# A change to a kernel

A Trainium2 kernel in raw Bass. Each change is traced through the code before it is run; then its result is given, and at the end why.

## The inputs

The reference program's inputs, by name, type and shape:

~~~text
x: float32 [6250, 256]
src: int32 [100000]
dst: int32 [100000]
L0_gnn_W: float32 [512, 256]
L0_gnn_b: float32 [256]
L0_mix_t: float32 [4]
L0_mix_w_qkv: float32 [256, 384]
L0_mix_mem_kv: float32 [2, 4, 32, 4]
L0_mix_w_out: float32 [128, 256]
L0_mix_b_out: float32 [256]
L0_mix_g_out: float32 [256]
L0_mix_g_pre: float32 [256]
L0_ffn_Wr: float32 [256, 8]
L0_ffn_br: float32 [8]
L0_ffn_ln_g: float32 [8, 256]
L0_ffn_ln_b: float32 [8, 256]
L0_ffn_W1: float32 [8, 256, 1024]
L0_ffn_b1: float32 [8, 1024]
L0_ffn_W2: float32 [8, 1024, 256]
L0_ffn_b2: float32 [8, 256]
~~~

## The kernel

This version passes the check below. Parts that the changes do not touch are left out, as marked.

~~~python
from contextlib import ExitStack
import concourse.bass as bass
from concourse import mybir
F32 = mybir.dt.float32
BF16 = mybir.dt.bfloat16
F32R = mybir.dt.float32r
I32 = mybir.dt.int32
U32 = mybir.dt.uint32
ALU = mybir.AluOpType
ACT = mybir.ActivationFunctionType
AX = mybir.AxisListType.X
ds = bass.ds
P = 128
N = 6250
D = 256
DC = D // P
NT = (N + P - 1) // P
TAIL = N - (NT - 1) * P
EDGES = 100000
EROWS = 784
EFULL, EREST = EDGES // P, EDGES % P
EJ, EP = 7, EROWS // 7
NOWHERE = 1 << 20
STEPS_J = 7
STEP_BLOCK = 8
S_GROUP = 4
BLOCKS = (EFULL + 1 + (NT - 1) + STEP_BLOCK - 1) // STEP_BLOCK
RT = 6
ACCW = D + 2
# ... lines 30 to 32 left out
SPLITS = 4
KVW = 2 * HID + 2
EXPERTS, HIDDEN = 8, 1024
# ... lines 36 to 38 left out
PAYW = 266
W_AT, ID_AT = D, D + EXPERTS
MOE_TILES = 106
OUT_ROWS = NT * P + P
EPS_LN = 1e-5
# ... lines 44 to 48 left out
    def after(self, ins):
        self.count = self.count + 1
        ins.then_inc(self.sem, 1)
        self.eng.wait_ge(self.sem, self.count)
def until(eng, sem, value):
    if isinstance(value, int) and value <= 0:
        return
    eng.wait_ge(sem, value)
def stand_alone(eng, passed):
    eng.sem_inc(passed, 1)
def repeat(eng, links, body, first, end):
    start = links.count if links else 0
    body(first)
    if end - first <= 1:
        return
    per = (links.count - start) if links else 0
    with eng.Fori(first + 1, end) as i:
        if links:
            links.count = start + (i - first) * per if per else start
        body(i)
    if links:
        links.count = start + (end - first) * per
# ... lines 71 to 81 left out
def build_program(nc, x, src, dst, gnn_W, gnn_b, w_qkv, mem_kv, w_out, b_out, g_out, g_pre,
                  Wr, br, ln_g, ln_b, W1, b1, W2, b2, out):
    ctx = ExitStack()
    with ctx:
# ... lines 86 to 110 left out
        def lend(stage, n):
            at = taken[stage]
            taken[stage] += n
            if stage != "a":
                assert at + n <= EXPERTS * HC * D - LATE
                return w2s[:, LATE + at:LATE + at + n]
            if at + n <= LATE:
                return w2s[:, at:at + n]
            at = max(at, LATE)
            taken[stage] = at + n
            at += NT * KVW - LATE
            assert at + n <= EXPERTS * DC * HIDDEN
            return w1s[:, at:at + n]
# ... lines 124 to 149 left out
        acc, acc_r = shared("acc", [P, NT + 1, ACCW])
        acc_flat = acc[:, :, :].rearrange("p t w -> p (t w)")
        edge_tabs, edge_tabs_r = shared("edge_tabs", [P, 2 * P * STEPS_J])
        srcT, dstT = edge_tabs[:, 0:P * STEPS_J].bitcast(I32), edge_tabs[:, P * STEPS_J:2 * P * STEPS_J]
        G = sb("G", [P, STEP_BLOCK, ACCW])
        S, S_r = shared("S", [P, 2, S_GROUP, P])
# ... lines 156 to 159 left out
        G_flat = G[:, :, :].rearrange("p k w -> p (k w)")
# ... lines 161 to 173 left out
        ident = sb("ident", [P, P])
        iota = sb("iota", [P, P])
        before = sb("before", [P, P], BF16)
# ... lines 177 to 180 left out
        rdeg = sb("rdeg", [P, NT])
# ... lines 182 to 184 left out
        Wr_s = sb("Wr_s", [P, DC, EXPERTS])
# ... lines 186 to 200 left out
        bg_bc, bo_bc, go_bc, M2, sB = (lend("b", D) for _ in range(5))
        drow_flat = lend("b", P * STEPS_J)[0:1, :]
        acc_at = drow_flat.bitcast(I32)
        cmpb = lend("b", 14 * 32).bitcast(BF16).rearrange("p (j d) -> p j d", j=14)
# ... lines 205 to 214 stand in the diff
            assert moe_at[0] <= (NT + 1) * ACCW
            return flat[:, moe_at[0] - n:moe_at[0]]
        xe = [inacc(PAYW) for _ in range(2)]
        xeT = [inacc(D) for _ in range(2)]
# ... lines 219 to 223 left out
        w2l = [inacc(HC * D, acc_r_flat) for _ in range(2)]
        hhi = [inacc(HIDDEN, acc_r_flat) for _ in range(2)]
        hlo = [S_r[:, :, :, :].rearrange("p a b n -> p (a b n)"), edge_tabs_r[:, 0:HIDDEN]]
# ... lines 227 to 233 stand in the diff
        pm = tiny(1)
        gpre = tiny(DC)
        svals = tiny(STEPS_J)
# ... lines 237 to 240 left out
        idcol = tiny(NT)
# ... lines 242 to 273 left out
        def tiny3(*shape):
            n = 1
            for k in shape:
                n *= k
            k = 0 if used3[0] + n <= D else 1
            used3[k] += n
# ... lines 280 to 290 stand in the diff
        oh1, oh2, wv, wt, rk, pp = (small4[:, k * RT * EXPERTS:(k + 1) * RT * EXPERTS].rearrange("p (t e) -> p t e", e=EXPERTS)
                                    for k in range(6))
        picked = sb("picked", [P, RT, EXPERTS], BF16)
        dcnt = sb("dcnt", [P, EXPERTS])
        bank = [ctx.enter_context(nc.psum_tensor(f"bank{i}", [P, 512], F32)) for i in range(8)]
        names = """consts_pool consts_dve weights_in neigh_in dve_links act_links sort_links edges_written edges_in
            unsorted_mm unsorted_ready edges_kept row_in row_hot row_rank row_pos row_out bases_mm edges_in_again
            sd_ready rstd_ready sel_ready
            cmp_ready counts_ready ecol_ready step_rows_out drow_in steps_in stepsf_ready stepT_ready tables_ready
            s_built p_ready acc_done idx_ready waits_passed
            xa_in kv_mm kv_act kv_dve kmaxT km_ready kmaxrowT kmaxrow_ready mk_exp ek_sub ek_exp ctx_mm
# ... lines 302 to 318 stand in the diff
        s_t = s_d.rearrange("t p d -> p t d")
        bu_t = bu_d.rearrange("t p d -> p t d")
        out_t = out.rearrange("(t p) d -> p t d", p=P)
        def units(body_iter, eng, links):
            repeat(eng, links, body_iter, 0, UN)
        def load_w2(eng, first, end, done):
            for e in range(first, end):
                eng.dma_start(w2s_r[:, e * HC * D:(e + 1) * HC * D].bitcast(F32R), w2hi_d[e]).then_inc(done, 16)
# ... lines 327 to 333 left out
        def _(sp):
# ... lines 335 to 341 left out
            sp.dma_start(x_all[0:TAIL, NT - 1, :], x[(NT - 1) * P:N, :]).then_inc(pair["x_in"][0], 16)
# ... lines 343 to 346 left out
            def store_unit(i, h, t0, nt):
                sp.wait_ge(pair["s_ready"][h], i + 1)
                sp.dma_start(s_t[:, ds(t0, nt), :], ss[h][:, 0:nt, :]).then_inc(pair["s_out"][h], 16)
                sp.wait_ge(pair["xnT_ready"][h], i + 1)
                sp.dma_start(xnT_t[:, ds(t0, nt), :], xnT[h][:, 0:nt, :]).then_inc(pair["xnT_out"][h], 16)
            def store_z(i, h, t0, nt):
                sp.wait_ge(pair["z_ready"][h], i + 1)
                sp.dma_start(z_t[:, ds(t0, nt), :], zs[h][:, 0:nt, :]).then_inc(pair["z_out"][h], 16)
# ... lines 355 to 394 left out
            def store_split(e, q, n):
                sp.wait_ge(s["w2_split"], n + 1)
                for to, frm in ((w2hi_d, w2hi), (w2lo_d, w2lo)):
                    sp.dma_start(to[ds(e, 1), :, q * QW:(q + 1) * QW].rearrange("o p n -> (o p) n"), frm).then_inc(s["w2_out"], 16)
# ... lines 399 to 414 left out
            store_split(EXPERTS - 1, SPLITS - 1, EXPERTS * SPLITS - 1)
            repeat(sp, None, io_b, SPLIT_END + 1, NT - 1)
            io_b(NT - 1, last=True)
            store_b(NT - 1)
# ... lines 419 to 447 stand in the diff
                until(sp, pair["xeT_ready"][h], i)
                sp.dma_start(xe[h][:, :], bucket_d[ds(r, P), :]).then_inc(pair["xe_in"][h], 16)
# ... lines 450 to 459 left out
        def _(pool):
# ... lines 461 to 470 left out
            iota_f(idcol, [[P, NT]], 0, 1).then_inc(s["consts_pool"], 1)
            pool.memset(acc_flat, 0.0).then_inc(s["consts_pool"], 1)
            def add_unit(i, h, t0, nt):
                pool.wait_ge(pair["xn_ready"][h], i + 1)
                until(pool, pair["s_out"][h], 16 * i)
                pool.tensor_tensor(ss[h][:, 0:nt, :], x_all[:, ds(t0, nt), :], xn[h][:, 0:nt, :], ALU.add).then_inc(pair["s_ready"][h], 1)
# ... lines 477 to 479 left out
            def sort_places():
                pool.wait_ge(s["unsorted_ready"], 2)
                with pool.If(pool.value_load(flag[0:1, 0:1], min_val=0, max_val=1) > 0):
                    def place(row):
                        pool.wait_ge(s["row_pos"], row + 1)
                        stand_alone(pool, s["waits_passed"])
                        for k in range(2):
                            pool.indirect_dma_start(out=edges_d.rearrange("r k (e o) -> (r k e) o", o=1),
                                                    out_offset=bass.IndirectOffsetOnAxis(ap=at_i[:, k:k + 1], axis=0),
                                                    in_=edge[:, k:k + 1], in_offset=None).then_inc(s["row_out"], 16)
                    repeat(pool, None, place, 0, EROWS)
                    pool.wait_ge(s["row_out"], 32 * EROWS)
            def step_rows():
                pool.wait_ge(s["ecol_ready"], 1)
                for j in range(STEPS_J):
                    pool.indirect_dma_start(out=steps_e[:, j].rearrange("p k e -> p (k e)"), out_offset=None,
                                            in_=edges_d.rearrange("r k e -> r (k e)"),
                                            in_offset=bass.IndirectOffsetOnAxis(ap=ecol_i[:, j:j + 1], axis=0)
# ... lines 498 to 507 left out
            def copy_idx(b, half):
                pool.tensor_copy(idx[half], srcT[:, ds(STEP_BLOCK * b, STEP_BLOCK)]).then_inc(s["idx_ready"], 1)
            def gather_block(b, half, turn, last=False):
                pool.wait_ge(s["idx_ready"], b + 1)
                for k in range(STEP_BLOCK):
# ... lines 513 to 520 left out
                    pool.indirect_dma_start(out=G_half[half][:, k, 0:D], out_offset=None, in_=z_d[:, :],
                                            in_offset=bass.IndirectOffsetOnAxis(ap=idx[half][:, k:k + 1], axis=0)
                                            ).then_inc(g_in[half][k // S_GROUP], 16)
# ... lines 524 to 529 left out
            gather_block(2, 0, 1)
            with pool.Fori(1, BLOCKS // 2 - 1) as i:
# ... lines 532 to 561 stand in the diff
                if not isinstance(i, int) or i > 0:
                    pool.wait_ge(pair["y_mm"][h], i)
# ... lines 564 to 568 left out
            def add_y(i, h):
# ... lines 570 to 572 left out
                pool.indirect_dma_start(out=out[:, :], out_offset=bass.IndirectOffsetOnAxis(ap=nid[h], axis=0),
                                        in_=ys[h], in_offset=None, compute_op=ALU.add).then_inc(pair["y_add"][h], 16)
# ... lines 575 to 582 left out
        def _(act):
# ... lines 584 to 600 left out
            def unit_sd(i, h, t0, nt):
                act.wait_ge(pair["var_ready"][h], i + 1)
                sd = mean_rstd[:, 1, ds(t0, nt)]
                act.activation(sd, sd, ACT.Sqrt).then_inc(pair["ln_sd"][h], 1)
            def copy_xnT(i, h, nt):
# ... lines 606 to 611 left out
                act.activation(xnT[h][:, 0:n, :], bank[2 * h][:, 0:n * D].rearrange("p (t d) -> p t d", d=D),
                               ACT.Copy).then_inc(pair["xnT_ready"][h], 1)
# ... lines 614 to 661 left out
            act.activation(r16[:, :], t49, ACT.Sqrt).then_inc(s["sd_ready"], 1)
            def kv(t):
                act.wait_ge(s["kv_mm"], t + 1)
                act.activation(kv_all[:, ds(t, 1), 0:2 * HID].rearrange("p o w -> p (o w)"), bank[4][:, 0:2 * HID], ACT.Copy,
                               scale=r16[:, ds(t, 1)]).then_inc(s["kv_act"], 1)
# ... lines 667 to 671 left out
            def exp_k(g, nt=8, rows=P):
                act.wait_ge(s["ek_sub"], g + 1)
                act.activation(ek[0:rows, 0:nt, :], ek[0:rows, 0:nt, :], ACT.Exp).then_inc(s["ek_exp"], 1)
# ... lines 675 to 679 left out
            def norm_o(t):
                act.wait_ge(s["o_evac"], t + 1)
                L.after(act.activation(sqj, o_s, ACT.Square, accum_out=ssB))
                act.activation(nrmB, ssB, ACT.Sqrt).then_inc(s["o_nrm"], 1)
            def copy_qT(t):
                act.wait_ge(s["qT_mm"], t + 1)
                until(act, s["o_mm"], t)
                act.activation(qT_s, bank[6][:, 0:P], ACT.Copy).then_inc(s["qT_sb"], 1)
# ... lines 688 to 691 left out
            def mix_and_fold(t):
# ... lines 693 to 697 left out
                act.activation(w, w, ACT.Copy, scale=lng[:, ds(j, 1)]).then_inc(s["fold_done"], 1)
            exp_q(0)
            copy_qT(0)
            repeat(act, L, mix, 1, 24)
            repeat(act, L, mix_and_fold, 24, 40)
            repeat(act, L, mix, 40, NT)
# ... lines 704 to 710 stand in the diff
                for tt in range(nt):
# ... lines 712 to 747 stand in the diff
                        act.wait_ge(pair["h_mm"][h], 2 * i + c // 4 + 1)
                    if c == 0:
                        until(act, pair["y_mm"][h], i)
                    a = act.activation(hT[h][:, c * P:(c + 1) * P], bank[2 * h + c // 4][:, (c % 4) * P:(c % 4 + 1) * P], ACT.Gelu,
                                       bias=b1c[h][:, c:c + 1])
# ... lines 753 to 759 left out
        def _(dve):
# ... lines 761 to 776 left out
            dve.tensor_scalar(ident[:, :], iota[:, :], pcol, None, ALU.is_equal).then_inc(s["consts_dve"], 1)
# ... lines 778 to 781 left out
            def stats(i, h, t0, nt):
# ... lines 783 to 792 left out
                dve.tensor_scalar(mean_rstd[:, 1, ds(t0, nt)], mv6[:, 0:nt, 1], EPS_LN, None, ALU.add).then_inc(pair["var_ready"][h], 1)
# ... lines 794 to 955 left out
            def walk(i, half, hooks={}):
                _, places = nc.values_load_multi_w_load_instructions(
# ... lines 958 to 984 left out
            dve.tensor_copy(kmaxb, km1.to_broadcast([P, HID])).then_inc(s["km_ready"], 1)
            dve.wait_ge(s["kmaxrowT"], 1)
            L.after(dve.tensor_copy(kmaxrow, bank[6][:, 0:P]))
            dve.tensor_tensor(mkT[:, :], mkT[:, :], kmaxrow[0:MEM], ALU.subtract).then_inc(s["kmaxrow_ready"], 1)
            def sub_k(g, nt=8, rows=P):
                until(dve, s["ctx_mm"], g + 0)
                dve.wait_ge(s["kv_act"], NT)
                dve.tensor_tensor(ek[0:rows, 0:nt, :], kv_all[0:rows, ds(8 * g, nt), 0:HID],
                                  kmaxrow[0:rows].rearrange("p (o d) -> p o d", o=1).to_broadcast([rows, nt, HID]),
                                  ALU.subtract).then_inc(s["ek_sub"], 1)
# ... lines 995 to 999 left out
            dve.scalar_tensor_tensor(out=ctxs, in0=bank[5][:, 0:HID], scalar=rS, in1=headmask,
                                     op0=ALU.mult, op1=ALU.mult).then_inc(s["ctx_ready"], 1)
# ... lines 1002 to 1008 left out
            def b_q1(t):
# ... lines 1010 to 1012 left out
                dve.tensor_tensor(q4, q4, heads(qm), ALU.subtract).then_inc(s["q_sub"], 1)
                until(dve, s["u_out"], 16 * t)
                dve.tensor_tensor(u_s, bank[4][:, HID:HID + D], bg_bc[:, :], ALU.add).then_inc(s["qu_evac"], 1)
            def b_q2(t):
# ... lines 1017 to 1019 left out
                dve.tensor_tensor(q4, q4, heads(rq), ALU.mult).then_inc(s["q_ready"], 1)
            def b_o1(t):
                dve.wait_ge(s["o_mm"], t + 1)
                dve.tensor_tensor(o_s, bank[7][:, 0:D], bo_bc[:, :], ALU.add).then_inc(s["o_evac"], 1)
            def b_o2(t):
# ... lines 1025 to 1030 left out
                dve.tensor_tensor(b_s, o_s, sB[:, :], ALU.add).then_inc(s["bu_ready"], 1)
# ... lines 1032 to 1038 left out
            def b_fold(e, n):
                dve.wait_ge(s["bf_mm"], 2 * e + n + 1)
                c = bacc[0:EXPERTS, n * 512:(n + 1) * 512]
                dve.scalar_tensor_tensor(out=c, in0=bank[5][0:EXPERTS, :], scalar=ident[0:EXPERTS, ds(e, 1)],
                                         in1=c, op0=ALU.mult, op1=ALU.add).then_inc(s["bf_evac"], 1)
# ... lines 1044 to 1066 left out
            for k in range(3):
                to = brows[32 * k:32 * k + EXPERTS, :]
                L.after(dve.tensor_copy(brows[0:EXPERTS, :] if k == 0 else bsplit[0:EXPERTS, :], bres[0:EXPERTS, :]))
                part = brows[0:EXPERTS, :] if k == 0 else bsplit[0:EXPERTS, :]
# ... lines 1071 to 1075 left out
            dve.memset(picked[:, :, :], 0.0).then_inc(s["late_free"], 1)
            blocks(dve, L, lambda i, h, turn: walk(i, h), B0 + NT + 1, BLOCKS)
            dve.wait_ge(s["acc_done"], STEP_BLOCK * BLOCKS)
# ... lines 1079 to 1097 stand in the diff
                for tt in range(nt):
# ... lines 1099 to 1105 stand in the diff
                stand_alone(dve, s["waits_passed"])
# ... lines 1107 to 1127 stand in the diff
                    a = dve.max(mx[:, tt, :], lg[:, tt, :])
                L.after(a)
                stand_alone(dve, s["waits_passed"])
                for tt in range(nt):
                    a = dve.max_index(ix[:, tt, :].bitcast(U32), mx[:, tt, :], lg[:, tt, :])
                L.after(a)
                L.after(dve.tensor_copy(ixf[:, 0:nt, :], ix[:, 0:nt, 0:2].bitcast(U32)))
# ... lines 1135 to 1154 stand in the diff
                                          eoff.rearrange("p (o e) -> p o e", o=1).to_broadcast([P, nt, EXPERTS]), ALU.add))
                dve.tensor_tensor(wv[:, 0:nt, :], rk[:, 0:nt, :], oh1[:, 0:nt, :], ALU.mult)
# ... lines 1157 to 1163 stand in the diff
                L.after(dve.reciprocal(w1[:, 0:nt], w1[:, 0:nt]))
                L.after(dve.tensor_tensor(w2[:, 0:nt], e2[:, 0:nt], w1[:, 0:nt], ALU.mult))
                def per_row(v):
# ... lines 1167 to 1189 stand in the diff
            dve.wait_ge(s["mtab_cnt"], 1)
            L.after(dve.tensor_copy(cf, bank[5][:, 64:64 + EXPERTS]))
            dve.tensor_tensor(padpos_i, padpos, cf, ALU.add)
            L.after(dve.tensor_scalar(ci, cf, float(P - 1), None, ALU.add))
# ... lines 1194 to 1202 left out
            L.after(dve.memset(sel[:, :, :], 0.0))
            for e in range(EXPERTS):
                a = dve.tensor_scalar(sel[0:96, e, :], pm[0:96].to_broadcast([96, P]), float(e), None, ALU.is_equal)
# ... lines 1206 to 1212 stand in the diff
            def first_layer(i, h):
                e = dve.value_load(moetab[0:1, ds(P + 2 * i + h, 1)], min_val=0, max_val=EXPERTS - 1)
                until(dve, pair["h_mm"][h], 2 * i)
# ... lines 1216 to 1219 left out
            def rows(i, h, e):
# ... lines 1221 to 1224 left out
            def weigh(i, h):
# ... lines 1226 to 1228 left out
                dve.tensor_scalar(ys[h], bank[6 + h][:, 0:D], wnow[h][:, 0:1], None, ALU.mult).then_inc(pair["ys_ready"][h], 1)
# ... lines 1230 to 1254 left out
        def _(pe):
# ... lines 1256 to 1313 left out
            def walk(i, half, turn, hooks={}):
                if -1 in hooks:
                    hooks[-1]()
                for k in range(STEP_BLOCK):
                    step = STEP_BLOCK * i + k
                    if k % S_GROUP == 0:
                        pe.wait_ge(g_in[half][k // S_GROUP], 16 * S_GROUP * (turn + 1))
                        pe.wait_ge(s["s_built"], 2 * i + k // S_GROUP + 1)
                    until(pe, s["acc_done"], step - 3)
                    pe.matmul(bank[k % 4][:, 0:ACCW], S_half[half][:, k // S_GROUP, k % S_GROUP, :], G_half[half][:, k, :], start=True, stop=True).then_inc(s["p_ready"], 1)
# ... lines 1324 to 1335 left out
            pe.transpose(bank[6][:, 0:P], kmax, ident[:, :]).then_inc(s["kmaxT"], 1)
            pe.wait_ge(s["km_ready"], 1)
            pe.transpose(bank[6][:, 0:P], kmaxb, ident[:, :]).then_inc(s["kmaxrowT"], 1)
# ... lines 1339 to 1353 left out
            pe.transpose(bank[6][:, 0:P], ctxs, ident[:, :]).then_inc(s["ctxT_mm"], 1)
# ... lines 1355 to 1363 left out
            def turn_q(t):
                pe.wait_ge(s["q_ready"], t + 1)
                pe.transpose(bank[6][:, 0:P], q_s, ident[:, :]).then_inc(s["qT_mm"], 1)
# ... lines 1367 to 1391 left out
            for c in range(HC):
                m = pe.matmul(bank[5][:, c * EXPERTS:(c + 1) * EXPERTS], bacc[0:EXPERTS, c * P:(c + 1) * P], ident[0:EXPERTS, 0:EXPERTS],
                              start=True, stop=True)
# ... lines 1395 to 1415 stand in the diff
                pe.wait_ge(s["pick_ready"], it + 1)
                for tt in range(nt):
                    to = bank[5][:, tt * EXPERTS:(tt + 1) * EXPERTS]
                    pe.matmul(to, before[:, :], picked[:, tt, :], start=True, stop=False)
                    for b in range(tt):
# ... lines 1421 to 1434 stand in the diff
            pe.wait_ge(s["sel_ready"], 1)
            def turn_x(i, h):
                pe.wait_ge(pair["xe_in"][h], 16 * (i + 1))
                until(pe, pair["xeT_ready"][h], i)
# ... lines 1439 to 1468 left out
            pe.wait_ge(s["w2_in"], 16 * EXPERTS)
# ... lines 1470 to 1499 left out
~~~

## The check

Each version is built for the chip and then run in the instruction-level simulator with its race detector on. The run must end, and the outputs must be finite and agree with the reference within bounds. A version can fail by a data race, a semaphore race, a deadlock, NaN or inf, wrong values, a read of memory that it has not written, or a refusal by the build. The simulator fills memory that was never written with NaN and refuses most reads of bytes that still belong to an earlier tile.

## Change 1, to the kernel above

~~~diff
--- before.py
+++ after.py
@@ -205,10 +205,9 @@
         sqj = lend("b", D)
         bsplit = lend("b", D // 2).bitcast(BF16)
         bu6 = [lend("c", RT * 2 * D).rearrange("p (t w) -> p t w", w=2 * D) for _ in range(2)]
-        h6 = lend("c", RT * D).rearrange("p (t w) -> p t w", w=D)
-        hT6 = G_flat[:, 0:RT * D].rearrange("p (t w) -> p t w", w=D)
+        xT6 = G_flat[:, 0:RT * D].rearrange("p (t w) -> p t w", w=D)
         squares = S_flat.bitcast(BF16)[:, 0:RT * D].rearrange("p (t w) -> p t w", w=D)
-        pay = edge_tabs[:, 0:RT * PAYW].rearrange("p (t w) -> p t w", w=PAYW)
+        pay = [v.rearrange("p (t w) -> p t w", w=PAYW) for v in (edge_tabs[:, 0:RT * PAYW], lend("c", RT * PAYW))]
         moe_at = [0]
         def inacc(n, flat=acc_flat):
             moe_at[0] += n
@@ -227,7 +226,6 @@
         wnext = [inacc(2) for _ in range(2)]
         wnow = [inacc(2) for _ in range(2)]
         nid = [inacc(2)[:, 0:1].bitcast(I32) for _ in range(2)]
-        pay_last = xe[0].rearrange("p (o w) -> p o w", o=1)
         moetab = inacc(2 * P)[0:1, :].bitcast(I32)
         sel = inacc(EXPERTS * P // 2).bitcast(BF16).rearrange("p (e n) -> p e n", n=P)
         pcol = tiny(1)
@@ -280,11 +278,11 @@
             assert used3[k] <= (D, 2 * P * STEPS_J - RT * PAYW)[k]
             v = small3[k][:, used3[k] - n:used3[k]]
             return v.rearrange("p (a b) -> p a b", b=shape[1]) if len(shape) == 2 else v
-        rn, nrm, ss6, ve, sd, rstd6, t2, sd2, r2, dl, e2, w1, w2 = (tiny3(RT) for _ in range(13))
+        rn, nrm, ss6, ratio, nbias, dl, e2, w1, w2 = (tiny3(RT) for _ in range(9))
+        ve, sd, rsd = (tiny3(RT, 2) for _ in range(3))
         st6, lg, mx, ix = tiny3(RT, 6), tiny3(RT, 8), tiny3(RT, 8), tiny3(RT, 8)
-        mv, ixf, posf, posi_f = tiny3(RT, 2), tiny3(RT, 2), tiny3(RT, 2), tiny3(RT, 2)
-        posi = posi_f.bitcast(I32)
-        posi_last = tiny3(1, 2).bitcast(I32)
+        mv, ixf, posf = tiny3(RT, 2), tiny3(RT, 2), tiny3(RT, 2)
+        posi = [tiny3(RT, 2).bitcast(I32) for _ in range(2)]
         tile_table = tiny3(2).bitcast(I32)
         padrow = G_flat[:, RT * D:RT * D + PAYW]
         small4 = sb("small4", [P, 6 * RT * EXPERTS])
@@ -302,17 +300,19 @@
             ctx_ready ctxT_mm ctxT_ready M2_mm M2_ready
             xb_in sb_in qu_mm qu_evac q_sub q_exp q_ready qT_mm qT_sb o_mm o_evac o_nrm bu_ready bu_out u_out
             w1_in w2raw_in w2_split w2_out bf_mm bf_evac fold_done b1_mm late_free w2_in
-            y_ready nrm_ready ve_ready sd_done h_ready t2_ready sd2_done hT_mm hT_ready
-            lg_mm pick_ready e2_ready rank_mm pay_ready scattered
+            y_ready nrm_ready x1_ready ve_ready sd_done scale_ready pay_x xT_mm xT_ready
+            lg_mm pick_ready e2_ready rank_mm pay_ready
             mtab_cnt mtab_ready mtab_out moetab_in zrows""".split()
         s = {n: sem(n) for n in names}
         pair = {n: [sem(f"{n}{h}") for h in range(2)] for n in (
             "x_in", "var_ready", "ln_sd", "xn_ready", "s_ready", "xnT_mm", "xnT_ready", "z_mm", "z_ready", "z_out", "xnT_out", "s_out",
-            "bu_in", "x1_out",
+            "bu_in", "x1_out", "scattered",
             "xe_in", "xeT_mm", "xeT_ready", "w1c_ready", "h_mm", "gelu", "h_split", "w2l_in", "y_mm", "ys_ready", "y_add")}
         g_in = [[sem(f"g_in{h}{k}") for k in range(STEP_BLOCK // S_GROUP)] for h in range(2)]
         UN = 8
-        SCATTERED = 16 * 2 * NT
+        SCATTERED = [16 * 2 * (1 + RT * UN // 2), 16 * 2 * RT * UN // 2]
+        def part(it, half, nt):
+            return 1 if nt == 1 else 2 * it + half
         x_t = x[0:(NT - 1) * P, :].rearrange("(t p) d -> p t d", p=P)
         z_t = z_d.rearrange("(t p) d -> p t d", p=P)
         xnT_t = xnT_d.rearrange("t p d -> p t d")
@@ -419,29 +419,37 @@
             sp.wait_ge(s["u_out"], 16 * NT)
             sp.wait_ge(s["bu_out"], 16 * NT)
             sp.wait_ge(s["late_free"], 1)
-            def load_u(it, b, turn, nt):
+            def load_u(b, turn, t0, nt=RT):
                 until(sp, pair["x1_out"][b], 16 * turn)
-                sp.dma_start(bu6[b][:, 0:nt, :], bu_t[:, ds(RT * it, nt), :]).then_inc(pair["bu_in"][b], 16)
-            def store_x1(it, b, nt):
-                sp.wait_ge(s["h_ready"], 2 * it + (nt + 2) // 3)
-                sp.dma_start(out_t[:, ds(RT * it, nt), :], bu6[b][:, 0:nt, 0:D]).then_inc(pair["x1_out"][b], 16)
-            def route_io(turn, last=False):
-                load_u(2 * turn + 1, 1, turn, RT)
-                store_x1(2 * turn, 0, RT)
-                load_u(2 * turn + 2, 0, turn + 1, 1 if last else RT)
-                store_x1(2 * turn + 1, 1, RT)
-            load_u(0, 0, 0, RT)
+                sp.dma_start(bu6[b][:, 0:nt, :], bu_t[:, ds(t0, nt), :]).then_inc(pair["bu_in"][b], 16)
+            def store_x1(it, b, t0, nt=RT):
+                sp.wait_ge(s["x1_ready"], it + 1)
+                sp.dma_start(out_t[:, ds(t0, nt), :], bu6[b][:, 0:nt, 0:D]).then_inc(pair["x1_out"][b], 16)
+            def load_next(it, b, turn):
+                sp.wait_ge(s["pay_x"], part(it, 1, RT))
+                load_u(b, turn, RT * it + RT + 1)
+            def route_io(turn):
+                store_x1(2 * turn + 1, 1, 2 * RT * turn + 1)
+                load_next(2 * turn + 1, 1, turn + 1)
+                store_x1(2 * turn + 2, 0, 2 * RT * turn + RT + 1)
+                load_next(2 * turn + 2, 0, turn + 2)
+            load_u(0, 0, 0, 1)
+            load_u(1, 0, 1)
             sp.wait_ge(s["late_free"], 2)
+            store_x1(0, 0, 0, 1)
+            sp.wait_ge(s["pay_x"], 1)
+            load_u(0, 1, RT + 1)
             repeat(sp, None, route_io, 0, UN // 2 - 1)
-            route_io(UN // 2 - 1, True)
-            store_x1(UN, 0, 1)
+            store_x1(UN - 1, 1, RT * (UN - 2) + 1)
+            store_x1(UN, 0, RT * (UN - 1) + 1)
             sp.wait_ge(s["mtab_ready"], 1)
             sp.dma_start(moetab_d.rearrange("k p -> p k"), tile_table,
                          allow_slow_non_contiguous=True).then_inc(s["mtab_out"], 16)
             sp.wait_ge(s["mtab_out"], 16)
             sp.dma_start(moetab[0:1, :], moetab_d.rearrange("(o k) p -> o (k p)", o=1)).then_inc(s["moetab_in"], 16)
             sp.wait_ge(s["zrows"], 16 * (EXPERTS + 2))
-            sp.wait_ge(s["scattered"], SCATTERED)
+            for h in range(2):
+                sp.wait_ge(pair["scattered"][h], SCATTERED[h])
             sp.wait_ge(s["moetab_in"], 16)
             def load_xe(i, h):
                 r = sp.value_load(moetab[0:1, ds(2 * i + h, 1)], min_val=0, max_val=PADROW)
@@ -532,30 +540,37 @@
                 gather_block(2 * i + 1, 1, i)
                 gather_block(2 * i + 2, 0, i + 1)
             gather_block(BLOCKS - 1, 1, BLOCKS // 2 - 1, True)
-            pool.wait_ge(s["w2_out"], 32 * EXPERTS * SPLITS)
-            pool.wait_ge(s["p_ready"], STEP_BLOCK * BLOCKS)
-            load_w2(pool, 0, EXPERTS // 2, s["w2_in"])
-            def scatters(it, nt=RT, rows=P, pay=pay, posi=posi):
+            def scatters(it, b, nt=RT, rows=P):
                 pool.wait_ge(s["pay_ready"], it + 1)
                 stand_alone(pool, s["waits_passed"])
                 for tt in range(nt):
+                    n = rows if tt == nt - 1 else P
                     for c in range(2):
                         pool.indirect_dma_start(out=bucket_d[:, :],
-                                                out_offset=bass.IndirectOffsetOnAxis(ap=posi[0:rows, tt, c:c + 1], axis=0),
-                                                in_=pay[0:rows, tt, :], in_offset=None).then_inc(s["scattered"], 16)
+                                                out_offset=bass.IndirectOffsetOnAxis(ap=posi[b][0:n, tt, c:c + 1], axis=0),
+                                                in_=pay[b][0:n, tt, :], in_offset=None).then_inc(pair["scattered"][b], 16)
+            def scatter_two(turn):
+                scatters(2 * turn + 1, 1)
+                scatters(2 * turn + 2, 0)
             pool.wait_ge(s["late_free"], 2)
             pool.dma_start(bucket_d[PADROW:PADROW + P, :], padrow).then_inc(s["zrows"], 16)
             pool.dma_start(out[NT * P:NT * P + P, :], padrow[:, 0:D]).then_inc(s["zrows"], 16)
-            repeat(pool, None, scatters, 0, UN)
-            scatters(UN, 1, TAIL, pay_last, posi_last)
+            scatters(0, 0, 1)
+            repeat(pool, None, scatter_two, 0, UN // 2 - 1)
+            pool.wait_ge(s["w2_out"], 32 * EXPERTS * SPLITS)
+            load_w2(pool, 0, EXPERTS // 2, s["w2_in"])
+            scatters(UN - 1, 1)
+            for h in range(2):
+                pool.wait_ge(pair["x1_out"][h], 16 * (UN // 2 + 1 - h))
+            pool.wait_ge(s["pay_ready"], UN + 1)
+            load_w2(pool, 4, 7, s["w2_in"])
+            scatters(UN, 0, RT, TAIL)
+            pool.wait_ge(pair["scattered"][1], SCATTERED[1])
+            load_w2(pool, 7, 8, s["w2_in"])
             pool.wait_ge(s["mtab_ready"], 1)
             for e in range(EXPERTS):
                 pool.indirect_dma_start(out=bucket_d[:, :], out_offset=bass.IndirectOffsetOnAxis(ap=padpos_i[:, e:e + 1], axis=0),
                                         in_=padrow, in_offset=None).then_inc(s["zrows"], 16)
-            for h in range(2):
-                pool.wait_ge(pair["x1_out"][h], 16 * (UN // 2 + 1 - h))
-            pool.wait_ge(s["pay_ready"], UN + 1)
-            load_w2(pool, EXPERTS // 2, EXPERTS, s["w2_in"])
             pool.wait_ge(s["zrows"], 16 * (EXPERTS + 2))
             def load_w2l(i, h):
                 e = pool.value_load(moetab[0:1, ds(P + 2 * i + h, 1)], min_val=0, max_val=EXPERTS - 1)
@@ -704,7 +719,7 @@
             norm_o(NT - 1)
             def r_relu(it, b, nt=RT):
                 for first in range(0, nt, 3):
-                    act.wait_ge(s["y_ready"], 2 * it + first // 3 + 1)
+                    act.wait_ge(s["y_ready"], part(it, first // 3, nt))
                     y = bu6[b][:, first:min(first + 3, nt), D:2 * D]
                     a = act.activation(y, y, ACT.Relu)
                 L.after(a)
@@ -712,36 +727,48 @@
                     a = act.activation(squares[:, tt, :], bu6[b][:, tt, D:2 * D], ACT.Square, accum_out=ss6[:, tt:tt + 1])
                 L.after(a)
                 act.activation(nrm[:, 0:nt], ss6[:, 0:nt], ACT.Sqrt).then_inc(s["nrm_ready"], 1)
-            def r_sd(it, nt):
+            def r_sd(it, nt=RT):
                 act.wait_ge(s["ve_ready"], it + 1)
-                act.activation(sd[:, 0:nt], ve[:, 0:nt], ACT.Sqrt).then_inc(s["sd_done"], 1)
-                act.wait_ge(s["t2_ready"], it + 1)
-                act.activation(sd2[:, 0:nt], t2[:, 0:nt], ACT.Sqrt).then_inc(s["sd2_done"], 1)
-            def r_hT(it, nt):
+                act.activation(sd[:, 0:nt, :], ve[:, 0:nt, :], ACT.Sqrt).then_inc(s["sd_done"], 1)
+            def r_pay(it, b, sent, nt=RT):
+                act.wait_ge(s["scale_ready"], it + 1)
+                until(act, pair["scattered"][b], 32 * sent)
+                for tt in range(nt):
+                    a = act.activation(pay[b][:, tt, 0:D], bu6[b][:, tt, 0:D], ACT.Identity, scale=rsd[:, tt, 1:2],
+                                       bias=nbias[:, tt:tt + 1])
+                    if tt % 3 == 2 or tt == nt - 1:
+                        a.then_inc(s["pay_x"], 1)
+            def r_xT(it, nt=RT):
+                until(act, s["lg_mm"], it)
                 for half in range((nt + 2) // 3):
-                    act.wait_ge(s["hT_mm"], 2 * it + half + 1)
+                    act.wait_ge(s["xT_mm"], part(it, half, nt))
                     left = min(nt - 3 * half, 3)
                     if left > 2:
-                        act.activation(hT6[:, 3 * half + 2, :], bank[2 * half + 1][:, 0:D], ACT.Copy)
+                        act.activation(xT6[:, 3 * half + 2, :], bank[2 * half + 1][:, 0:D], ACT.Copy)
                     n = min(left, 2)
-                    act.activation(hT6[:, 3 * half:3 * half + n, :], bank[2 * half][:, 0:n * D].rearrange("p (t d) -> p t d", d=D),
-                                   ACT.Copy).then_inc(s["hT_ready"], 1)
-            def r_e2(it, nt):
+                    act.activation(xT6[:, 3 * half:3 * half + n, :], bank[2 * half][:, 0:n * D].rearrange("p (t d) -> p t d", d=D),
+                                   ACT.Copy).then_inc(s["xT_ready"], 1)
+            def r_e2(it, nt=RT):
                 act.wait_ge(s["pick_ready"], it + 1)
                 act.activation(e2[:, 0:nt], dl[:, 0:nt], ACT.Exp).then_inc(s["e2_ready"], 1)
-            def route(turn, last=False):
-                for b in range(2):
-                    it = 2 * turn + b
-                    r_sd(it, RT)
-                    r_hT(it, RT)
-                    r_relu(it + 1, 1 - b, 1 if last and b else RT)
-                    r_e2(it, RT)
-            r_relu(0, 0)
-            repeat(act, L, route, 0, UN // 2 - 1)
-            route(UN // 2 - 1, True)
-            r_sd(UN, 1)
-            r_hT(UN, 1)
-            r_e2(UN, 1)
+            def route(it, b, sent, before=RT, last=False):
+                r_sd(it)
+                if not last:
+                    r_relu(it + 1, 1 - b)
+                r_e2(it - 1, before)
+                r_pay(it, b, sent)
+                r_xT(it)
+            def route_two(turn, last=False):
+                route(2 * turn + 1, 1, RT * turn, 1 if isinstance(turn, int) and turn == 0 else RT)
+                route(2 * turn + 2, 0, RT * turn + 1, last=last)
+            r_relu(0, 0, 1)
+            r_sd(0, 1)
+            r_relu(1, 1)
+            r_pay(0, 0, 0, 1)
+            r_xT(0, 1)
+            repeat(act, L, route_two, 0, UN // 2 - 1)
+            route_two(UN // 2 - 1, True)
+            r_e2(UN)
             def gelu(i, h):
                 for c in range(HC):
                     if c % 4 == 0:
@@ -1079,19 +1106,19 @@
             deg = acc[:, 0:NT, D:D + 1].rearrange("p t o -> p (t o)")
             L.after(dve.tensor_scalar(rdeg[:, :], deg, 1.0, None, ALU.max))
             L.after(dve.reciprocal(rdeg[:, :], rdeg[:, :]))
-            for tt in range(RT):
-                dve.memset(pay[:, tt, ID_AT:PAYW], 0.0)
+            for b in range(2):
+                dve.memset(pay[b][:, :, ID_AT:PAYW], 0.0)
             L.after(dve.memset(padrow, 0.0))
             dve.tensor_scalar(padrow[:, ID_AT:ID_AT + 1], pcol, float(NT * P), None, ALU.add).then_inc(s["late_free"], 1)
-            def r_y(it, b, turn, nt=RT):
+            def r_y(b, turn, t0, nt=RT):
                 dve.wait_ge(pair["bu_in"][b], 16 * (turn + 1))
                 for tt in range(nt):
                     y = bu6[b][:, tt, D:2 * D]
-                    a = dve.scalar_tensor_tensor(out=y, in0=acc[:, ds(RT * it + tt, 1), 0:D].rearrange("p o d -> p (o d)"),
-                                                 scalar=rdeg[:, ds(RT * it + tt, 1)], in1=y, op0=ALU.mult, op1=ALU.add)
+                    a = dve.scalar_tensor_tensor(out=y, in0=acc[:, ds(t0 + tt, 1), 0:D].rearrange("p o d -> p (o d)"),
+                                                 scalar=rdeg[:, ds(t0 + tt, 1)], in1=y, op0=ALU.mult, op1=ALU.add)
                     if tt % 3 == 2 or tt == nt - 1:
                         a.then_inc(s["y_ready"], 1)
-            def r_x1(it, b, nt):
+            def r_x1(it, b, nt=RT):
                 dve.wait_ge(s["nrm_ready"], it + 1)
                 L.after(dve.tensor_scalar(rn[:, 0:nt], nrm[:, 0:nt], TINY, None, ALU.max))
                 L.after(dve.reciprocal(rn[:, 0:nt], rn[:, 0:nt]))
@@ -1099,7 +1126,8 @@
                     x1 = bu6[b][:, tt, 0:D]
                     a = dve.scalar_tensor_tensor(out=x1, in0=bu6[b][:, tt, D:2 * D], scalar=rn[:, tt:tt + 1],
                                                  in1=x1, op0=ALU.mult, op1=ALU.add)
-                L.after(a)
+                a.then_inc(s["x1_ready"], 1)
+                dve.wait_ge(s["x1_ready"], it + 1)
                 for tt in range(nt):
                     a = dve.bn_stats(st6[:, tt, :], bu6[b][:, tt, 0:D])
                 L.after(a)
@@ -1107,21 +1135,20 @@
                 for tt in range(nt):
                     a = dve.bn_aggr(mv[:, tt, :], st6[:, tt, :])
                 L.after(a)
-                dve.tensor_scalar(ve[:, 0:nt], mv[:, 0:nt, 1], EPS_LN, None, ALU.add).then_inc(s["ve_ready"], 1)
-            def r_h(it, b, nt):
+                dve.tensor_scalar(ve[:, 0:nt, 0:1], mv[:, 0:nt, 1:2], EPS_LN, None, ALU.add)
+                dve.tensor_scalar(ve[:, 0:nt, 1:2], mv[:, 0:nt, 1:2], 1.0 + EPS_LN, EPS_LN * EPS_LN, ALU.mult, ALU.add
+                                  ).then_inc(s["ve_ready"], 1)
+            def r_scale(it, nt=RT):
                 dve.wait_ge(s["sd_done"], it + 1)
-                L.after(dve.reciprocal(rstd6[:, 0:nt], sd[:, 0:nt]))
-                for tt in range(nt):
-                    a = dve.tensor_scalar(h6[:, tt, :], bu6[b][:, tt, 0:D], mv[:, tt, 0:1], rstd6[:, tt:tt + 1],
-                                          ALU.subtract, ALU.mult)
-                    if tt % 3 == 2 or tt == nt - 1:
-                        a.then_inc(s["h_ready"], 1)
-                L.after(dve.tensor_tensor(t2[:, 0:nt], mv[:, 0:nt, 1], rstd6[:, 0:nt], ALU.mult))
-                L.after(dve.tensor_tensor(t2[:, 0:nt], t2[:, 0:nt], rstd6[:, 0:nt], ALU.mult))
-                dve.tensor_scalar(t2[:, 0:nt], t2[:, 0:nt], EPS_LN, None, ALU.add).then_inc(s["t2_ready"], 1)
-            def r_pick(it, nt, rows):
+                L.after(dve.reciprocal(rsd[:, 0:nt, :], sd[:, 0:nt, :]))
+                dve.tensor_tensor(ratio[:, 0:nt].rearrange("p (t o) -> p t o", o=1), sd[:, 0:nt, 1:2], rsd[:, 0:nt, 0:1], ALU.mult)
+                dve.scalar_tensor_tensor(out=nbias[:, 0:nt].rearrange("p (t o) -> p t o", o=1), in0=mv[:, 0:nt, 0:1], scalar=-1.0,
+                                         in1=rsd[:, 0:nt, 1:2], op0=ALU.mult, op1=ALU.mult).then_inc(s["scale_ready"], 1)
+            def r_pick(it, nt=RT, tail=False):
                 dve.wait_ge(s["lg_mm"], it + 1)
                 L.after(dve.tensor_tensor(lg[:, 0:nt, :], bank[6][:, 0:nt * EXPERTS].rearrange("p (t e) -> p t e", e=EXPERTS),
+                                          ratio[:, 0:nt].rearrange("p (t o) -> p t o", o=1).to_broadcast([P, nt, EXPERTS]), ALU.mult))
+                L.after(dve.tensor_tensor(lg[:, 0:nt, :], lg[:, 0:nt, :],
                                           br_bc.rearrange("p (o e) -> p o e", o=1).to_broadcast([P, nt, EXPERTS]), ALU.add))
                 stand_alone(dve, s["waits_passed"])
                 for tt in range(nt):
@@ -1135,20 +1162,15 @@
                 i8 = iota8.rearrange("p (o e) -> p o e", o=1).to_broadcast([P, nt, EXPERTS])
                 dve.tensor_tensor(oh1[:, 0:nt, :], i8, ixf[:, 0:nt, 0:1].to_broadcast([P, nt, EXPERTS]), ALU.is_equal)
                 L.after(dve.tensor_tensor(oh2[:, 0:nt, :], i8, ixf[:, 0:nt, 1:2].to_broadcast([P, nt, EXPERTS]), ALU.is_equal))
-                if rows < P:
-                    L.after(dve.memset(picked[:, :, :], 0.0))
-                dve.tensor_tensor(picked[0:rows, 0:nt, :], oh1[0:rows, 0:nt, :], oh2[0:rows, 0:nt, :], ALU.add)
+                if tail:
+                    L.after(dve.memset(picked[:, nt - 1, :], 0.0))
+                    dve.tensor_tensor(picked[0:TAIL, nt - 1, :], oh1[0:TAIL, nt - 1, :], oh2[0:TAIL, nt - 1, :], ALU.add)
+                n = nt - 1 if tail else nt
+                dve.tensor_tensor(picked[:, 0:n, :], oh1[:, 0:n, :], oh2[:, 0:n, :], ALU.add)
                 dve.tensor_tensor(dl[:, 0:nt], mx[:, 0:nt, 1], mx[:, 0:nt, 0], ALU.subtract).then_inc(s["pick_ready"], 1)
-            def r_place(it, nt, pay=pay, posi=posi):
-                dve.wait_ge(s["sd2_done"], it + 1)
-                if nt == RT:
-                    until(dve, s["scattered"], 16 * 2 * RT * it)
-                else:
-                    dve.memset(pay[:, 0, ID_AT:PAYW], 0.0)
-                L.after(dve.reciprocal(r2[:, 0:nt], sd2[:, 0:nt]))
-                for tt in range(nt):
-                    dve.tensor_scalar(pay[:, tt, 0:D], h6[:, tt, :], r2[:, tt:tt + 1], None, ALU.mult)
-                dve.tensor_copy(pay[:, 0:nt, ID_AT:ID_AT + 1], idcol[:, ds(RT * it, nt)].rearrange("p (t o) -> p t o", o=1))
+            def r_place(it, b, sent, t0, nt=RT):
+                until(dve, pair["scattered"][b], 32 * sent)
+                dve.tensor_copy(pay[b][:, 0:nt, ID_AT:ID_AT + 1], idcol[:, ds(t0, nt)].rearrange("p (t o) -> p t o", o=1))
                 dve.tensor_reduce(dcnt[:, :], picked[:, 0:nt, :].rearrange("p t e -> p e t"), AX, ALU.add)
                 dve.wait_ge(s["rank_mm"], it + 1)
                 L.after(dve.tensor_tensor(rk[:, 0:nt, :], bank[5][:, 0:nt * EXPERTS].rearrange("p (t e) -> p t e", e=EXPERTS),
@@ -1157,7 +1179,7 @@
                 L.after(dve.tensor_tensor(pp[:, 0:nt, :], rk[:, 0:nt, :], oh2[:, 0:nt, :], ALU.mult))
                 dve.tensor_reduce(posf[:, 0:nt, 0], wv[:, 0:nt, :], AX, ALU.add)
                 L.after(dve.tensor_reduce(posf[:, 0:nt, 1], pp[:, 0:nt, :], AX, ALU.add))
-                dve.tensor_copy(posi[:, 0:nt, :], posf[:, 0:nt, :])
+                dve.tensor_copy(posi[b][:, 0:nt, :], posf[:, 0:nt, :])
                 dve.tensor_tensor(cnt[:, :], cnt[:, :], dcnt[:, :], ALU.add)
                 dve.wait_ge(s["e2_ready"], it + 1)
                 L.after(dve.tensor_scalar(w1[:, 0:nt], e2[:, 0:nt], 1.0, None, ALU.add))
@@ -1167,23 +1189,30 @@
                     return v[:, 0:nt].rearrange("p (t o) -> p t o", o=1).to_broadcast([P, nt, EXPERTS])
                 dve.tensor_tensor(wv[:, 0:nt, :], oh1[:, 0:nt, :], per_row(w1), ALU.mult)
                 L.after(dve.tensor_tensor(wt[:, 0:nt, :], oh2[:, 0:nt, :], per_row(w2), ALU.mult))
-                dve.tensor_tensor(pay[:, 0:nt, W_AT:W_AT + EXPERTS], wv[:, 0:nt, :], wt[:, 0:nt, :], ALU.add).then_inc(s["pay_ready"], 1)
+                dve.tensor_tensor(pay[b][:, 0:nt, W_AT:W_AT + EXPERTS], wv[:, 0:nt, :], wt[:, 0:nt, :], ALU.add).then_inc(s["pay_ready"], 1)
                 dve.wait_ge(s["pay_ready"], it + 1)
-            def route(turn, last=False):
-                for b in range(2):
-                    it = 2 * turn + b
-                    r_x1(it, b, RT)
-                    r_h(it, b, RT)
-                    r_y(it + 1, 1 - b, turn + b, 1 if last and b else RT)
-                    r_pick(it, RT, P)
-                    r_place(it, RT)
-            r_y(0, 0, 0)
-            repeat(dve, L, route, 0, UN // 2 - 1)
-            route(UN // 2 - 1, True)
-            r_x1(UN, 0, 1)
-            r_h(UN, 0, 1)
-            r_pick(UN, 1, TAIL)
-            r_place(UN, 1, pay_last, posi_last)
+            def route(it, b, turn, sent, before=RT, last=False):
+                r_x1(it, b)
+                if not last:
+                    r_y(1 - b, turn, RT * it + 1)
+                r_pick(it - 1, before)
+                r_scale(it)
+                if before == 1:
+                    r_place(0, 0, 0, 0, 1)
+                else:
+                    r_place(it - 1, 1 - b, sent, RT * (it - 1) - RT + 1)
+            def route_two(turn, last=False):
+                first = isinstance(turn, int) and turn == 0
+                route(2 * turn + 1, 1, turn + 1, RT * (turn - 1) + 1, 1 if first else RT)
+                route(2 * turn + 2, 0, turn + 1, RT * turn, last=last)
+            r_y(0, 0, 0, 1)
+            r_x1(0, 0, 1)
+            r_y(1, 0, 1)
+            r_scale(0, 1)
+            repeat(dve, L, route_two, 0, UN // 2 - 1)
+            route_two(UN // 2 - 1, True)
+            r_pick(UN, RT, True)
+            r_place(UN, 0, RT * (UN // 2 - 1) + 1, RT * UN - RT + 1)
             cf, ntf, ce = (rk[:, k, :] for k in range(3))
             ci, dl8, j8 = pp[:, 0, :].bitcast(I32), pp[:, 1, :], pp[:, 2, :]
             rc, ec = ss6[:, 0:1], ss6[:, 1:2]
@@ -1206,7 +1235,8 @@
             a.then_inc(s["sel_ready"], 1)
             dve.wait_ge(s["moetab_in"], 16)
             dve.wait_ge(s["fold_done"], 2 * EXPERTS)
-            dve.wait_ge(s["scattered"], SCATTERED)
+            for h in range(2):
+                dve.wait_ge(pair["scattered"][h], SCATTERED[h])
             def split_h(i, h):
                 dve.wait_ge(pair["gelu"][h], 2 * i + 2)
                 split(dve, L, hhi[h], hlo[h], hT[h]).then_inc(pair["h_split"][h], 1)
@@ -1395,21 +1425,21 @@
             m.then_inc(s["b1_mm"], 1)
             blocks(pe, None, lambda i, h, turn: walk(i, h, turn), B0 + NT + 1, BLOCKS)
             pe.wait_ge(s["acc_done"], STEP_BLOCK * BLOCKS)
-            def r_turn(it, nt=RT):
+            def r_turn(it, b, nt=RT):
                 for half in range((nt + 2) // 3):
-                    pe.wait_ge(s["h_ready"], 2 * it + half + 1)
+                    pe.wait_ge(s["pay_x"], part(it, half, nt))
                     for tt in range(3 * half, min(3 * half + 3, nt)):
                         at = (tt - 3 * half) % 2 * D
                         for c in range(DC):
                             m = pe.transpose(bank[2 * half + (tt - 3 * half) // 2][:, at + c * P:at + (c + 1) * P],
-                                             h6[:, tt, c * P:(c + 1) * P], ident[:, :])
-                    m.then_inc(s["hT_mm"], 1)
+                                             pay[b][:, tt, c * P:(c + 1) * P], ident[:, :])
+                    m.then_inc(s["xT_mm"], 1)
             def r_logits(it, nt=RT):
                 for half in range((nt + 2) // 3):
-                    pe.wait_ge(s["hT_ready"], 2 * it + half + 1)
+                    pe.wait_ge(s["xT_ready"], part(it, half, nt))
                     for tt in range(3 * half, min(3 * half + 3, nt)):
                         for c in range(DC):
-                            m = pe.matmul(bank[6][:, tt * EXPERTS:(tt + 1) * EXPERTS], hT6[:, tt, c * P:(c + 1) * P], Wr_s[:, c, :],
+                            m = pe.matmul(bank[6][:, tt * EXPERTS:(tt + 1) * EXPERTS], xT6[:, tt, c * P:(c + 1) * P], Wr_s[:, c, :],
                                           start=(c == 0), stop=(c == DC - 1))
                 m.then_inc(s["lg_mm"], 1)
             def r_rank(it, nt=RT):
@@ -1421,14 +1451,17 @@
                         pe.matmul(to, ones_b[:, :], picked[:, b, :], start=False, stop=False)
                     m = pe.matmul(to, ones_b[:, :], cnt[:, :], start=False, stop=True)
                 m.then_inc(s["rank_mm"], 1)
-            def route(it):
-                r_turn(it)
+            def route(it, b, before=RT):
+                r_rank(it - 1, before)
+                r_turn(it, b)
                 r_logits(it)
-                r_rank(it)
-            repeat(pe, None, route, 0, UN)
-            r_turn(UN, 1)
-            r_logits(UN, 1)
-            r_rank(UN, 1)
+            def route_two(turn):
+                route(2 * turn + 1, 1, 1 if isinstance(turn, int) and turn == 0 else RT)
+                route(2 * turn + 2, 0)
+            r_turn(0, 0, 1)
+            r_logits(0, 1)
+            repeat(pe, None, route_two, 0, UN // 2)
+            r_rank(UN)
             pe.wait_ge(s["pay_ready"], UN + 1)
             pe.matmul(bank[5][:, 64:64 + EXPERTS], ones_b[:, :], cnt[:, :], start=True, stop=True).then_inc(s["mtab_cnt"], 1)
             pe.wait_ge(s["moetab_in"], 16)
~~~

### Trace

1. Inventory, in diff order.
- Buffers: `h6` goes, `hT6` becomes `xT6` in G. `pay` becomes two buffers, `edge_tabs` and `lend("c", 1596)`. `pay_last`, `posi_last`, `r2`, `sd2` and `t2` go; `ratio`, `nbias`, two-wide `ve/sd/rsd` and two `posi` come.
- Semaphores: `x1_ready`, `scale_ready`, `pay_x`, `xT_*`, the paired `scattered` and `part()`.
- SP: unit 0 has one tile, units 1 to 8 have six. New loads and stores on `bu6`.
- Pool: scatters per half; `load_w2` in pieces 0-4, 4-7, 7-8.
- ACT: `r_pay` writes payload columns 0:256; order sd, relu, e2, pay, xT.
- DVE: `r_scale` replaces `r_h`; pick and place run one unit late; `r_place` loses `sd2_done` and `L.after(dve.reciprocal(r2...))`.
- PE: rank of the previous unit, then transposes of `pay[b]`, then logits.

2. Tiles: 1 + 8*6 = 49 = NT, and unit it starts at 6(it-1)+1. SP trip 0 stores units 1 and 2 at tiles 1 and 7 and loads unit 3 at 6+7 = 13 and unit 4 at 19. Trip 2 loads units 7 and 8; the tail stores tiles 37 and 43. `load_next(2t+2, 0, turn+2)` waits x1_out[0] for t+2 stores, which is right. `r_y(0, t+1)` waits the load with index t+1. These agree.

3. `part`: unit 0 increments once, each later unit twice, so halves of unit 1 are 2 and 3, of unit 8 16 and 17. `y_ready`, `pay_x`, `xT_mm` and `xT_ready` all follow that.

4. Scatter counts: half 0 has 1+24 tiles, 800; half 1 has 24, 768. `SCATTERED` matches. ACT waits 6t tiles before unit 2t+1 and 6t+1 before 2t+2. DVE place(2t) waits 6(t-1)+1, place(2t+1) waits 6t, and the final place waits 19 tiles, 608. All are the earlier uses of the same half.

5. Small space: `tiny3` in the first area takes 54+36+36+48+48 = 222. `ix` goes to the second (48), then `mv` and `ixf` reach 246; `posf` and two `posi` bring the second to 84 of 196, and `tile_table` makes 248 of 256. It fits.

6. Could `pay[1]` be overwritten by `load_w2`? Stage c now takes 6144+1596 = 7740 columns; w2s has 16384. `LATE` is left out. With a late base at 8192, bu6 ends at 14336, where expert 7 starts. Experts 4 to 6 wait x1_out 80 and 64 and pay_ready 9; expert 7 waits scattered[1] 768. A larger base moves pay[1] only further into expert 7. The stage-b tenants under the early `pay[1]` memset are partly left out, so nothing is decided there.

7. Deadlock over the delayed units? DVE route(1) needs nrm 2 (ACT relu(1)), then the load of unit 2 (SP after pay_x 1), then lg_mm 1, then sd_done 2. Place(0) needs rank 1 (PE after pick 1) and e2 1, which ACT reaches before `r_pay(1)`. In a middle trip `r_pay(it)` needs the scatter of it-2, whose place ran in route(it-1). At the end, scatters through unit 6 precede the w2_out wait. No cycle.

8. Cross-engine reuse. `rsd/nbias`: scale(it) follows pick(it-1), which waits lg_mm of it-1, reached through pay_x. Banks 0-3: turn(it) follows both xT_ready halves. Bank 6: logits(it) follows rank(it-1), which waited pick_ready. Bank 5: rank(it) follows place(it-1). `xT6`: `until(act, s["lg_mm"], it)`. Each has its line.

9. Arithmetic: the second variance plus epsilon, scaled by v+e, is v(1+e)+e*e, which `ve[..., 1:2]` holds. `ratio = sd1*rsd0` restores first-norm logits before the bias. The values are right.

10. `repeat` derives `per` from the first body. Does nt = 1 for unit 0 change the number of `L.after` calls? In `r_pick` and `r_place` the calls stand outside the tile loops, so the count is the same; tail extras stand outside `repeat`.

11. Removed waits in `r_place`. The old one had `L.after(dve.reciprocal(r2...))` before `dve.tensor_reduce(dcnt[:, :], picked...)`. That wait on DVE's own link semaphore also ordered the `picked` writes before the reduce. Does something replace it? In routes 1 to 8, `r_scale(it)` stands between pick and place, with `L.after(dve.reciprocal(rsd...))`. Closed there.

12. The last trip is `r_pick(UN, RT, True)` followed directly by `r_place(UN, 0, 19, 43)`. After the last `L.after` (the memset of tile 5), DVE issues the `picked[0:TAIL, nt - 1, :]` add, the `picked[:, 0:n, :]` add, the `dl` subtract with pick_ready, then waits scattered[0] for 608, a copy into `pay[0]`, and the reduce that reads `picked`. The 608 comes from units 0, 2, 4 and 6, so it says nothing of unit 8's pick. DVE never waits pick_ready, and `rank_mm` is waited only after the reduce. No semaphore orders the `picked` writes with this read.

13. Does program order suffice? The Trainium skill's Vector engine page says the DRAIN does not make a same-engine read-after-write safe and that the semaphore does. It also says one intervening operation removed the stale reads measured, so the numbers may be right on silicon. That is a measurement, not an ordering, and this kernel links every such dependence on DVE, even the old last unit's memset before its id copy. A detector that orders by semaphores would report the pair.

14. Weighing: counts, slots and cross-engine reuse close. The open place is the final `picked` read, met on every schedule once the last unit is placed. The lesser uncertainties are whether two instructions in between satisfy the detector, and the hidden stage-b tenants of `pay[1]`. A data race between the `picked` adds and the `dcnt` reduce is the forecast.

Verdict before the run: it fails with a data race (chance of passing: 27 in 100).

### Result

The version failed with a data race.

~~~text
RaceCondition: Single-core race (core 0)
READ(picked) without proper synchronization with prior op WRITE(picked) which is DVE instruction #2673, but this READ is only synchronized with DVE instructions through #2672.
Prior Instruction I-8145 : DVE TensorTensor wait:S[dve_links]>=613 out=[dt.bfloat16@picked_set+40:[[48, 106], [1, 8]]] in=[dt.float32@small4_set+40:[[288, 106], [1, 8]], dt.float32@small4_set+88:[[288, 106], [1, 8]]] op=AluOpType.add 
Current Instruction I-8150 : DVE TensorReduce out=[dt.float32@dcnt_set:[[8, 128], [1, 8]]] in=[dt.bfloat16@picked_set:[[48, 128], [1, 8], [8, 6]]] op=AluOpType.add axis=AxisListType.X 
~~~

## Trying a fix

Step 12 found it: I-8145, #2673, is the 106-partition add into `picked`; I-8150 is the `dcnt` reduce, ordered only through #2672, the memset. Linking the second add, #2674 by count, covers both writes and replaces the link lost with `r2`, for every caller of `r_pick`.

~~~diff
--- before.py
+++ after.py
@@ -1167,5 +1167,5 @@
                     dve.tensor_tensor(picked[0:TAIL, nt - 1, :], oh1[0:TAIL, nt - 1, :], oh2[0:TAIL, nt - 1, :], ALU.add)
                 n = nt - 1 if tail else nt
-                dve.tensor_tensor(picked[:, 0:n, :], oh1[:, 0:n, :], oh2[:, 0:n, :], ALU.add)
+                L.after(dve.tensor_tensor(picked[:, 0:n, :], oh1[:, 0:n, :], oh2[:, 0:n, :], ALU.add))
                 dve.tensor_tensor(dl[:, 0:nt], mx[:, 0:nt, 1], mx[:, 0:nt, 0], ALU.subtract).then_inc(s["pick_ready"], 1)
             def r_place(it, b, sent, t0, nt=RT):
~~~

DVE now waits for the later `picked` add before the `dl` subtract, so both adds precede the reduce. Each `r_pick` gains one link, the same in every repeated body, so `per` stays constant; no space changes. The wait is on DVE's own earlier instruction and cannot form a cycle. The remaining risk is a fault after unit 8's placement, such as the split expert loads, which the stop could have hidden. Chance of passing: 86 in 100.

The patched version passed the check.

The pass confirms that one link after the second `picked` add satisfies the check for both adds; it was not run on a chip. The patch cures the fault for the check and keeps the delayed units. It gives up issuing the `dl` subtract before the second add completes. In routes 1 to 8 `r_scale` already supplied a link before the reduce, so the new wait is needed only for the last unit.

## Why change 1 failed

The deciding rule of the check is that on VectorE a read counts as ordered after a write of the same engine only through a completion wait or an explicit drain, not through program order or instructions in between. The message applies it; the Trainium skill's VectorE page states that the DRAIN after an operation does not by itself make such a read safe. Before the change `L.after(dve.reciprocal(r2[:, 0:nt], sd2[:, 0:nt]))` protected the reduce. At least two DVE operations stand between either add and the reduce, and that page measured that one removed the stale reads, so a chip likely gives right values (not run).

On a chip. Only the checker objects to this; by the code and the pages no harm to the result on a chip follows (not run).

The trace in hindsight. The forecast was right. Steps 11 and 12 decided it, and both hold: the first found the removed link and the units that stay covered, the second the last unit that does not. Step 6 rested on a guessed base of 8192 because `LATE` is left out, and it left the stage-b tenants undecided. The result settles step 14's doubt about the detector: the second add, the `dl` subtract and the copy into `pay[0]`, which stand between the reported add and the reduce, do not satisfy it. The patched version's pass settles, for the simulator, the doubt about `pay[1]`.

To carry over. When a change removes or moves an instruction whose completion its own engine waits for, check every path, the units peeled off a loop included, for same-engine writes that only this wait ordered before a later read.
